# A change to a kernel

A Trainium2 kernel in Tile. Each change is traced through the code before it is run; then its result is given, and at the end why.

## The inputs

From the reference program:

~~~python
kernel_name = 'mk_seq_preln_d1_jaxref_r8_f7b0b5'
_drawn_inputs = setup_inputs
def setup_inputs(seed: int=0):
    np.random.seed(seed)
    _w = jnp.asarray
    def _L0_attn_setup():
        import jax, jax.numpy as jnp
        import numpy as np
        import math
        DIM, NHEAD, WINDOW = (128, 16, 128)
        DK = DIM // NHEAD
        key = jax.random.key(seed)
        k1, k2, k3 = jax.random.split(key, 3)
        x = jax.random.normal(k1, (4, 256, DIM), dtype=jnp.float32)
        w_qkv = jax.random.normal(k2, (3 * DIM, DIM), dtype=jnp.float32) * (1.0 / math.sqrt(DIM))
        w_proj = jax.random.normal(k3, (DIM, DIM), dtype=jnp.float32) * (1.0 / math.sqrt(DIM))
        return {'x': x, 'w_qkv': w_qkv, 'w_proj': w_proj}
    _L0_attn_in = _L0_attn_setup()
    def _L0_ffn_setup():
        import jax, jax.numpy as jnp
        import numpy as np
        TOPK = 8
        BN_EPS = 1e-05
        key = jax.random.key(seed)
        ks = jax.random.split(key, 5)
        b, n, d = (2, 128, 128)
        h, nk, kd = (8, 32, 128)
        ne = nk * nk
        scale = 0.02
        return {'inputs': jax.random.normal(ks[0], (b, n, d), jnp.float32), 'gamma': jnp.ones((d,), jnp.float32), 'beta': jnp.zeros((d,), jnp.float32), 'w_q': jax.random.normal(ks[1], (2 * h * kd, d), jnp.float32) * scale, 'keys': jax.random.normal(ks[2], (h, nk, 2, kd), jnp.float32) * scale, 'key_in': jax.random.normal(ks[3], (ne, d), jnp.float32) * scale, 'key_out': jax.random.normal(ks[4], (ne, d), jnp.float32) * scale}
    _L0_ffn_in = _L0_ffn_setup()
    _d = {'L0_attn_x': _L0_attn_in['x'], 'L0_attn_w_qkv': _L0_attn_in['w_qkv'], 'L0_attn_w_proj': _L0_attn_in['w_proj'], 'L0_ffn_gamma': _L0_ffn_in['gamma'], 'L0_ffn_beta': _L0_ffn_in['beta'], 'L0_ffn_w_q': _L0_ffn_in['w_q'], 'L0_ffn_keys': _L0_ffn_in['keys'], 'L0_ffn_key_in': _L0_ffn_in['key_in'], 'L0_ffn_key_out': _L0_ffn_in['key_out']}
    _x0 = _d['L0_attn_x']
    _d['L0_attn_x'] = jax.random.normal(jax.random.fold_in(jax.random.key(seed), 1), (16, 512, 128), dtype=_x0.dtype)
    del _x0
    return _d
def setup_inputs(seed=0):
    import zlib
    import numpy as np
    out = dict(_drawn_inputs(seed))
    spreads = {'L0_ffn_gamma': (1.0, 0.6), 'L0_ffn_beta': (0.0, 0.8)}
    factors = {'L0_ffn_w_q': 8.0, 'L0_ffn_keys': 8.0, 'L0_ffn_key_in': 8.0, 'L0_ffn_key_out': 8.0}
    for name, (base, spread) in spreads.items():
        noise = np.random.default_rng([zlib.crc32(name.encode()), seed]).standard_normal(out[name].shape)
        drawn = base * np.exp(spread * noise) if base else spread * noise
        out[name] = jnp.asarray(drawn.astype(out[name].dtype))
    for name, factor in factors.items():
        out[name] = (out[name] * factor).astype(out[name].dtype)
    return out
~~~

## The kernel

This version passes the check below.

~~~python
import math
from contextlib import ExitStack
import concourse.bass as bass
import concourse.tile as tile
from concourse import mybir
from concourse._compat import with_exitstack
from concourse.masks import make_identity
F32 = mybir.dt.float32
BF16 = mybir.dt.bfloat16
I32 = mybir.dt.int32
U32 = mybir.dt.uint32
AF = mybir.ActivationFunctionType
ALU = mybir.AluOpType
AX = mybir.AxisListType
PSUM = bass.MemoryType.PSUM
P = 128
EPS = 1e-5
MASKED = 1e9
HIGHEST = 3.4028234663852886e38
LOWEST = -HIGHEST
def bc(ap, axis, n):
    ap = ap.unsqueeze(axis)
    shape = list(ap.shape)
    shape[axis] = n
    return ap.to_broadcast(shape)
def together(*steps):
    steps = list(steps)
    while steps:
        steps = [s for s in steps if next(s, steps) is not steps]
@with_exitstack
def kernel_body(
    ctx: ExitStack,
    tc: tile.TileContext,
    x: bass.AP,
    w_qkv: bass.AP,
    w_proj: bass.AP,
    gamma: bass.AP,
    beta: bass.AP,
    w_q: bass.AP,
    keys: bass.AP,
    key_in: bass.AP,
    key_out: bass.AP,
    out: bass.AP,
):
    nc = tc.nc
    B, T, D = x.shape
    NH = 16
    DK = D // NH
    NQ = T // P
    NG = NH // 4
    H, NK = keys.shape[0], keys.shape[1]
    NE = NK * NK
    NBLK = NE // P
    TOPK = 8
    CH = 4
    NCH = B // CH
    const = ctx.enter_context(tc.tile_pool(name="const", bufs=1))
    keep = ctx.enter_context(tc.tile_pool(name="keep", bufs=1))
    w_qkv_sb = const.tile([P, 3, D], F32, name="w_qkv_sb")
    nc.scalar.dma_start(w_qkv_sb, w_qkv.rearrange("(c o) d -> o c d", o=P))
    w_proj_sb = const.tile([P, D], F32, name="w_proj_sb")
    nc.scalar.dma_start(w_proj_sb, w_proj)
    xs = []
    for b in range(B):
        t = keep.tile([P, NQ, D], F32, name=f"x_{b}")
        nc.sync.dma_start(t, x[b].rearrange("(t p) d -> p t d", p=P))
        xs.append(t)
    gb = const.tile([P, 2], F32, name="gb")
    nc.scalar.dma_start(gb[:, 0:1], gamma.unsqueeze(1))
    nc.scalar.dma_start(gb[:, 1:2], beta.unsqueeze(1))
    key_out_sb = const.tile([P, NBLK, D], F32, name="key_out_sb")
    nc.scalar.dma_start(key_out_sb, key_out.rearrange("(c p) d -> p c d", p=P))
    ident = const.tile([P, P], F32, name="ident")
    make_identity(nc, ident)
    ident_bf = const.tile([P, P], BF16, name="ident_bf")
    nc.vector.tensor_copy(ident_bf, ident)
    eps = const.tile([P, 1], F32, name="eps")
    nc.gpsimd.memset(eps, EPS)
    band_f = const.tile([P, 2, P], F32, name="band_f")
    nc.gpsimd.memset(band_f, 0.0)
    for i, sign in ((0, 1), (1, -1)):
        nc.gpsimd.affine_select(
            out=band_f[:, i], in_=band_f[:, i], compare_op=ALU.is_ge, fill=-MASKED,
            base=0, pattern=[[sign, P]], channel_multiplier=-sign,
        )
    band = const.tile([P, 2, P], BF16, name="band")
    nc.vector.tensor_copy(band, band_f)
    sel = const.tile([P, 2, NK, NK], BF16, name="sel")
    for v in range(2):
        nc.vector.tensor_tensor(
            sel[:, v],
            bc(ident_bf[:, 64 * v : 64 * v + 32], 2, NK),
            bc(ident_bf[:, 64 * v + 32 : 64 * v + 64], 1, NK),
            ALU.add,
        )
    iota_i = const.tile([P, NK, TOPK], I32, name="iota_i")
    nc.gpsimd.iota(iota_i, pattern=[[1, NK], [0, TOPK]], base=0, channel_multiplier=0)
    iota = const.tile([P, NK, TOPK], BF16, name="iota")
    nc.vector.tensor_copy(iota, iota_i)
    rank_i = const.tile([P, H, TOPK], I32, name="rank_i")
    nc.gpsimd.iota(rank_i, pattern=[[0, H], [-1, TOPK]], base=TOPK, channel_multiplier=0)
    rank = const.tile([P, H, TOPK], BF16, name="rank")
    nc.vector.tensor_copy(rank, rank_i)
    wqT = const.tile([P, D], F32, name="wqT")
    wkT = const.tile([P, D], F32, name="wkT")
    wvT = const.tile([P, D], F32, name="wvT")
    wprojT = const.tile([P, D], F32, name="wprojT")
    key_inT = const.tile([P, NE], F32, name="key_inT")
    wsim = const.tile([P, H * 2 * NK], F32, name="wsim")
    with tc.tile_pool(name="prep", bufs=1) as prep, tc.tile_pool(
        name="prep_ps", bufs=2, space=PSUM
    ) as prep_ps:
        wt_ps = prep_ps.tile([P, 4, P], F32, tag="pp", name="wt_ps")
        for c in range(3):
            nc.tensor.transpose(wt_ps[:, c], w_qkv_sb[:, c], ident)
        nc.tensor.transpose(wt_ps[:, 3], w_proj_sb, ident)
        nc.vector.tensor_copy(wqT, wt_ps[:, 0])
        nc.vector.tensor_copy(wkT, wt_ps[:, 1])
        nc.vector.tensor_copy(wvT, wt_ps[:, 2])
        nc.vector.tensor_copy(wprojT, wt_ps[:, 3])
        key_in_sb = prep.tile([P, NBLK, D], F32, name="key_in_sb")
        nc.scalar.dma_start(key_in_sb, key_in.rearrange("(c p) d -> p c d", p=P))
        keys_sb = prep.tile([P, 2, 2, D], F32, name="keys_sb")
        nc.scalar.dma_start(
            keys_sb.rearrange("q c p d -> q c (p d)"),
            keys.rearrange("(c a) k p d -> (a k) c (p d)", c=2),
        )
        w_q_sb = prep.tile([P, 2 * H, D], F32, name="w_q_sb")
        nc.scalar.dma_start(w_q_sb, w_q.rearrange("(c k) d -> k c d", k=P))
        for half in range(2):
            ki_ps = prep_ps.tile([P, 4, P], F32, tag="pp", name=f"ki_ps_{half}")
            for c in range(4):
                nc.tensor.transpose(ki_ps[:, c], key_in_sb[:, 4 * half + c], ident)
            nc.scalar.copy(
                key_inT[:, 512 * half : 512 * half + 512],
                ki_ps.rearrange("p c e -> p (c e)"),
            )
        keysT = prep.tile([P, 2, 2, P], F32, name="keysT")
        kt_ps = prep_ps.tile([P, 4, P], F32, tag="pp", name="kt_ps")
        for c in range(2):
            for s in range(2):
                nc.tensor.transpose(kt_ps[:, 2 * c + s], keys_sb[:, c, s], ident)
        nc.vector.tensor_copy(keysT.rearrange("p c s k -> p (c s) k"), kt_ps)
        ws_ps = prep_ps.tile([P, H * 2 * NK], F32, tag="pp", name="ws_ps")
        for h in range(H):
            for s in range(2):
                col = (2 * h + s) * NK
                nc.tensor.matmul(
                    ws_ps[:, col : col + NK],
                    lhsT=w_q_sb[:, s * H + h],
                    rhs=keysT[:, h // 4, s, (h % 4) * NK : (h % 4 + 1) * NK],
                    start=True,
                    stop=True,
                )
        nc.vector.tensor_copy(wsim, ws_ps)
    far = ctx.enter_context(tc.tile_pool(name="far", bufs=1, space=bass.MemoryType.DRAM))
    xT = [far.tile([P, T], F32, name=f"xT_{b}") for b in range(B)]
    bn_st = keep.tile([P, B, 6], F32, name="bn_st")
    out_v = out.rearrange("b (t p) d -> b p t d", p=P)
    with ExitStack() as at:
        ln = at.enter_context(tc.tile_pool(name="ln", bufs=2))
        fix = at.enter_context(tc.tile_pool(name="fix", bufs=1))
        w2 = at.enter_context(tc.tile_pool(name="w2", bufs=2))
        w3 = at.enter_context(tc.tile_pool(name="w3", bufs=3))
        dr = at.enter_context(tc.tile_pool(name="dr", bufs=2, space=bass.MemoryType.DRAM))
        ps_s = at.enter_context(tc.tile_pool(name="ps_s", bufs=2, space=PSUM))
        ps_e = at.enter_context(tc.tile_pool(name="ps_e", bufs=2, space=PSUM))
        ps_m = at.enter_context(tc.tile_pool(name="ps_m", bufs=2, space=PSUM))
        VW = 32
        vaug = []
        for i in range(3):
            v = fix.tile([P, NQ, NH, VW], F32, name=f"vaug_{i}")
            nc.gpsimd.memset(v, 0.0)
            nc.gpsimd.memset(v[:, :, :, DK : DK + 1], 1.0)
            vaug.append(v)
        NR = 96
        NU, NBUF = B * NG, 6
        qst, kst = [], []
        for i in range(NBUF):
            q = fix.tile([P, 4, T], BF16, name=f"qst_{i}")
            nc.gpsimd.memset(q, 0.0)
            qst.append(q)
            k = fix.tile([P, 4, T], BF16, name=f"kst_{i}")
            nc.vector.memset(k, 1.0)
            kst.append(k)
        pieced = {}
        attns = {}
        def ln_stats(c, name):
            mv = ln.tile([P, CH * NQ, 2], F32, tag=f"mv{name}", name=f"mv{name}_{c}")
            for i in range(CH * NQ):
                st = ln.tile([P, 6], F32, tag="st", name=f"st{name}_{c}_{i}", bufs=4)
                nc.vector.bn_stats(st, xs[c * CH + i // NQ][:, i % NQ])
                nc.vector.bn_aggr(mv[:, i], st)
            rstd = ln.tile([P, CH * NQ], F32, tag=f"rs{name}", name=f"rs{name}_{c}")
            nc.scalar.activation(rstd, mv[:, :, 1], AF.Sqrt, bias=eps)
            nc.vector.reciprocal(rstd, rstd)
            return mv, rstd
        def normalised_T(b, mv, rstd, dst, tag):
            xn = w2.tile([P, NQ, D], F32, tag="xn", name=f"{tag}_{b}")
            for t in range(NQ):
                i = (b % CH) * NQ + t
                nc.vector.tensor_scalar(
                    xn[:, t], xs[b][:, t], mv[:, i, 0:1], rstd[:, i : i + 1],
                    ALU.subtract, ALU.mult,
                )
            ps = ps_m.tile([P, NQ, P], F32, tag="m", name=f"{tag}_ps_{b}")
            for t in range(NQ):
                nc.tensor.transpose(ps[:, t], xn[:, t], ident)
            nc.scalar.copy(dst, ps.rearrange("p t q -> p (t q)"))
        def pieces(full, dst, n):
            rest = w2.tile([P, T], F32, tag="rest", name=f"rest_{n}")
            nc.gpsimd.tensor_copy(dst[:, 0], full)
            nc.gpsimd.tensor_tensor(rest, full, dst[:, 0], ALU.subtract)
            nc.gpsimd.tensor_copy(dst[:, 1], rest)
            nc.gpsimd.tensor_tensor(dst[:, 2], rest, dst[:, 1], ALU.subtract)
        def prepare(b, mv, rstd):
            xnT = w2.tile([P, T], F32, tag="xnT", name=f"xnT_{b}")
            normalised_T(b, mv, rstd, xnT, "xn")
            yield
            yield
            for what, w in (("q", wqT), ("k", wkT)):
                ps = ps_m.tile([P, T], F32, tag="m", name=f"{what}_ps_{b}")
                nc.tensor.matmul(ps, lhsT=w, rhs=xnT, start=True, stop=True)
                full = w2.tile([P, T], F32, tag="full", name=f"{what}f_{b}")
                nc.scalar.mul(full, ps, 1.0 / math.sqrt(DK) if what == "q" else 1.0)
                yield
                yield
                pc = w2.tile([P, 3, T], BF16, tag="pc", name=f"{what}p_{b}")
                pieces(full, pc, f"{what}_{b}")
                via = dr.tile([3, P, T], BF16, tag=f"{what}v", name=f"{what}v_{b}")
                nc.sync.dma_start(via.rearrange("s c t -> c s t"), pc)
                pieced[what, b] = via
                yield
            va = vaug[b % 3]
            v_ps = ps_m.tile([P, NQ, NH, DK], F32, tag="m", name=f"v_ps_{b}")
            for t in range(NQ):
                nc.tensor.matmul(
                    v_ps[:, t].rearrange("p h k -> p (h k)"),
                    lhsT=xnT[:, t * P : (t + 1) * P], rhs=wvT, start=True, stop=True,
                )
            nc.vector.tensor_copy(va[:, :, :, 0:DK], v_ps)
            yield
        def lay(n):
            b, g = divmod(n, NG)
            for what, st in (("q", qst[n % NBUF]), ("k", kst[n % NBUF])):
                src = pieced[what, b].rearrange("s (h d) t -> s d h t", d=DK)
                for i in range(3):
                    for j in range(3):
                        r = (3 * i + j) * DK
                        nc.sync.dma_start(
                            st[r : r + DK], src[i if what == "q" else j, :, 4 * g : 4 * g + 4]
                        )
        def near(t):
            return [u for u in (t - 1, t, t + 1) if 0 <= u < NQ]
        def greatest(n):
            q, k = qst[n % NBUF], kst[n % NBUF]
            top = w2.tile([P, NQ, 4], F32, tag="mx", name=f"mx_{n}")
            for t in range(NQ):
                us = near(t)
                k0, w = us[0] * P, len(us) * P
                for h in range(4):
                    s_ps = ps_s.tile([P, 3, P], F32, tag="s", name=f"s_ps_{n}_{t}_{h}")
                    nc.tensor.matmul(
                        s_ps[:, 0:3:2] if len(us) == 3 else s_ps[:, int(t == 0)],
                        lhsT=ident_bf, rhs=band if len(us) == 3 else band[:, int(t == 0)],
                        start=True, stop=False, skip_group_check=True,
                    )
                    s = s_ps.rearrange("p u k -> p (u k)")[:, 0:w]
                    nc.tensor.matmul(
                        s, lhsT=q[0:NR, h, t * P : (t + 1) * P], rhs=k[0:NR, h, k0 : k0 + w],
                        start=False, stop=True, skip_group_check=True,
                    )
                    nc.vector.tensor_reduce(top[:, t, h : h + 1], s, AX.X, ALU.max)
                yield
            mp = w2.tile([P, NQ, 3, 4], BF16, tag="mp", name=f"mp_{n}")
            rest = w2.tile([P, NQ, 4], F32, tag="mr", name=f"mr_{n}")
            nc.vector.tensor_scalar_mul(mp[:, :, 0], top, -1.0)
            nc.vector.scalar_tensor_tensor(
                rest, top, -1.0, mp[:, :, 0], ALU.mult, ALU.subtract
            )
            nc.vector.tensor_copy(mp[:, :, 1], rest)
            nc.vector.tensor_tensor(mp[:, :, 2], rest, mp[:, :, 1], ALU.subtract)
            mT_ps = ps_m.tile([12, NQ, P], BF16, tag="m", name=f"mT_ps_{n}")
            for t in range(NQ):
                nc.tensor.transpose(
                    mT_ps[:, t], mp[:, t].rearrange("p s h -> p (s h)"), ident_bf
                )
            mT = w2.tile([12, T], BF16, tag="mT", name=f"mT_{n}")
            nc.scalar.copy(mT, mT_ps.rearrange("r t q -> r (t q)"))
            for i in range(3):
                nc.sync.dma_start(q[NR + i : NR + i + 1], mT[4 * i : 4 * i + 4])
        def attend(n):
            b, g = divmod(n, NG)
            q, k, va = qst[n % NBUF], kst[n % NBUF], vaug[b % 3]
            if g == 0:
                attns[b] = w2.tile([P, NQ, NH, DK], F32, tag="attn", name=f"attn_{b}")
            attn = attns[b]
            o_ps = ps_m.tile([P, T], F32, tag="m", name=f"o_ps_{n}")
            for u in range(NQ):
                ts = near(u)
                q0, w = ts[0] * P, len(ts) * P
                pT = w3.tile([P, 4, 3 * P], F32, tag="pT", name=f"pT_{n}_{u}")
                for pair in range(2):
                    e_ps = ps_e.tile([P, 2, T], F32, tag="e", name=f"e_ps_{n}_{u}_{pair}")
                    for j in range(2):
                        nc.tensor.matmul(
                            e_ps[:, j, 0:w],
                            lhsT=k[:, 2 * pair + j, u * P : (u + 1) * P],
                            rhs=q[:, 2 * pair + j, q0 : q0 + w], start=True, stop=True,
                        )
                    nc.scalar.activation(
                        pT[:, 2 * pair : 2 * pair + 2, 0:w], e_ps[:, :, 0:w], AF.Exp
                    )
                for t in ts:
                    if t != u:
                        side = pT[:, :, (t - ts[0]) * P : (t - ts[0] + 1) * P]
                        sign = 1 if t < u else -1
                        nc.gpsimd.affine_select(
                            out=side, in_=side, compare_op=ALU.is_ge, fill=0.0, base=0,
                            pattern=[[0, 4], [sign, P]], channel_multiplier=-sign,
                        )
                for j in range(4):
                    nc.tensor.matmul(
                        o_ps[32 * j : 32 * j + 32, q0 : q0 + w], lhsT=va[:, u, 4 * g + j],
                        rhs=pT[:, j, 0:w], start=u == 0, stop=u == NQ - 1,
                        skip_group_check=True,
                    )
                yield
            oT = w2.tile([P, T], F32, tag="oT", name=f"oT_{n}")
            nc.scalar.copy(oT, o_ps)
            t_ps = ps_m.tile([P, NQ, 4, VW], F32, tag="m", name=f"t_ps_{n}")
            for t in range(NQ):
                nc.tensor.transpose(
                    t_ps[:, t].rearrange("p j k -> p (j k)"), oT[:, t * P : (t + 1) * P], ident
                )
            rec = w2.tile([P, NQ, 4], F32, tag="rec", name=f"rec_{n}")
            nc.vector.reciprocal(rec, t_ps[:, :, :, DK])
            nc.vector.tensor_tensor(
                attn[:, :, 4 * g : 4 * g + 4], t_ps[:, :, :, 0:DK], bc(rec, 3, DK), ALU.mult
            )
            if g < NG - 1:
                return
            a_ps = ps_m.tile([P, NQ, P], F32, tag="m", name=f"a_ps_{b}")
            for t in range(NQ):
                nc.tensor.transpose(a_ps[:, t], attn[:, t].rearrange("p h k -> p (h k)"), ident)
            aT = w2.tile([P, T], F32, tag="aT", name=f"aT_{b}")
            nc.scalar.copy(aT, a_ps.rearrange("p t q -> p (t q)"))
            y_ps = ps_m.tile([P, NQ, D], F32, tag="m", name=f"y_ps_{b}")
            for t in range(NQ):
                nc.tensor.matmul(
                    y_ps[:, t], lhsT=aT[:, t * P : (t + 1) * P], rhs=wprojT, start=True, stop=True
                )
            nc.vector.tensor_add(xs[b], y_ps, xs[b])
        def second_norm(c):
            mv, rstd = ln_stats(c, "b")
            for b in range(c * CH, (c + 1) * CH):
                t = w2.tile([P, T], F32, tag="xnT", name=f"xiT_{b}")
                normalised_T(b, mv, rstd, t, "xi")
                nc.vector.bn_stats(bn_st[:, b], t)
                nc.sync.dma_start(xT[b], t)
        AHEAD, LAID = 2, 4
        norms = {0: ln_stats(0, "a")}
        preparing = iter(())
        for n in range(-2 * NG, NU):
            b, g = n // NG, n % NG
            if g == 0 and b + 2 < B:
                preparing = prepare(b + 2, *norms[(b + 2) // CH])
            if g == 1 and b % CH == CH - 3 and b > 0 and b // CH + 1 < NCH:
                norms[b // CH + 1] = ln_stats(b // CH + 1, "a")
            steps = []
            if n >= 0:
                steps.append(attend(n))
            if 0 <= n + AHEAD < NU:
                steps.append(greatest(n + AHEAD))
            together(*steps, (x for x, _ in zip(preparing, range(2 if g else 4))))
            if g == NG - 1:
                together(preparing)
            if 0 <= n + LAID < NU:
                lay(n + LAID)
            if g == NG - 1 and b % CH == CH - 2 and b > CH:
                second_norm(b // CH - 1)
        second_norm(NCH - 1)
    bn_mv = const.tile([P, 2], F32, name="bn_mv")
    nc.vector.bn_aggr(bn_mv, bn_st.rearrange("p b s -> p (b s)"))
    bn_a = const.tile([P, 1], F32, name="bn_a")
    nc.scalar.activation(bn_a, bn_mv[:, 1:2], AF.Sqrt, bias=eps)
    nc.vector.reciprocal(bn_a, bn_a)
    nc.vector.tensor_mul(bn_a, bn_a, gb[:, 0:1])
    b1 = ctx.enter_context(tc.tile_pool(name="b1", bufs=1))
    b2 = ctx.enter_context(tc.tile_pool(name="b2", bufs=2))
    b3 = ctx.enter_context(tc.tile_pool(name="b3", bufs=3))
    wp = ctx.enter_context(tc.tile_pool(name="wp", bufs=3))
    ps_d = ctx.enter_context(tc.tile_pool(name="ps_d", bufs=2, space=PSUM))
    ps_w = ctx.enter_context(tc.tile_pool(name="ps_w", bufs=2, space=PSUM))
    ps_x = ctx.enter_context(tc.tile_pool(name="ps_x", bufs=2, space=PSUM))
    RUNS = ((0, 1, 8, 0), (1, 1, 4, 8), (2, 2, 2, 12), (4, 4, 1, 16))
    NC = 20
    NPAIR = H // 2
    PROD = 2
    HP = P // 2
    half_8 = const.tile([P, 1], F32, name="half_8")
    nc.gpsimd.memset(half_8, TOPK + 0.5)
    never = const.tile([P, P], BF16, name="never")
    nc.vector.tensor_scalar_mul(never, ident, -(2.0**40))
    def begin(b):
        xt = b2.tile([P, T], F32, tag="xt", name=f"xt_{b}")
        nc.sync.dma_start(xt, xT[b])
        xb = b2.tile([P, T], F32, tag="xb", name=f"xb_{b}")
        nc.vector.tensor_scalar(xb, xt, bn_mv[:, 0:1], bn_a, ALU.subtract, ALU.mult)
        nc.scalar.activation(xb, xb, AF.Identity, bias=gb[:, 1:2])
        pcs = []
        for c in range(PROD, NPAIR):
            s_ps = ps_x.tile([P, T], F32, tag="x", name=f"simT_ps_{b}_{c}")
            nc.tensor.matmul(
                s_ps, lhsT=wsim[:, c * P : (c + 1) * P], rhs=xb, start=True, stop=True
            )
            full = b2.tile([P, T], F32, tag="full", name=f"simT_{b}_{c}")
            nc.scalar.copy(full, s_ps)
            pc = b3.tile([P, 3, T], BF16, tag=f"pc{c}", name=f"pc_{b}_{c}")
            rest = b2.tile([P, T], F32, tag="rest", name=f"rest_{b}_{c}")
            nc.gpsimd.tensor_copy(pc[:, 0], full)
            nc.gpsimd.tensor_tensor(rest, full, pc[:, 0], ALU.subtract)
            nc.gpsimd.tensor_copy(pc[:, 1], rest)
            nc.gpsimd.tensor_tensor(pc[:, 2], rest, pc[:, 1], ALU.subtract)
            pcs.append(pc)
        gel = b2.tile([P, NBLK, T], F32, tag="gel", name=f"gel_{b}")
        for c in range(NBLK):
            d_ps = ps_x.tile([P, T], F32, tag="x", name=f"dn_ps_{b}_{c}")
            nc.tensor.matmul(
                d_ps, lhsT=key_inT[:, c * P : (c + 1) * P], rhs=xt, start=True, stop=True
            )
            nc.scalar.activation(gel[:, c], d_ps, AF.Gelu)
        tc.keep_in_program_order(
            nc.scalar.preload_act_table_set("natural_log_exp_and_others")
        )
        o_sb = b2.tile([P, NQ, D], F32, tag="o_sb", name=f"o_sb_{b}")
        return xb, pcs, gel, o_sb
    def routing(b, t, xb, routed):
        n = f"{b}_{t}"
        sim_ps = ps_x.tile([P, 2 * H, NK], F32, tag="x", name=f"sim_ps_{n}")
        nc.tensor.matmul(
            sim_ps.rearrange("p c k -> p (c k)"), lhsT=xb[:, t * P : (t + 1) * P], rhs=wsim,
            start=True, stop=True,
        )
        sim = b2.tile([P, 2 * H, NK], F32, tag="sim", name=f"sim_{n}")
        nc.scalar.copy(sim, sim_ps)
        top = b2.tile([P, 2 * H, TOPK], F32, tag="top", name=f"top_{n}")
        idx = b2.tile([P, 2 * H, TOPK], U32, tag="idx", name=f"idx_{n}")
        yield
        for c in range(2 * H):
            nc.vector.max(top[:, c], sim[:, c])
        top_v = top.rearrange("p (h s) k -> p h s k", s=2)
        cand = b2.tile([P, H, NC], F32, tag="cand", name=f"cand_{n}")
        for a, na, nb, at in RUNS:
            nc.gpsimd.tensor_tensor(
                cand[:, :, at : at + na * nb].rearrange("p h (a b) -> p h a b", b=nb),
                bc(top_v[:, :, 0, a : a + na], 3, nb), bc(top_v[:, :, 1, 0:nb], 2, na), ALU.add,
            )
        yield
        for c in range(2 * H):
            nc.vector.max_index(idx[:, c], top[:, c], sim[:, c])
            if c % 8 == 7:
                yield
        best = b2.tile([P, H, TOPK], F32, tag="best", name=f"best_{n}")
        left = b2.tile([P, H, NC], F32, tag="left", name=f"left_{n}")
        for h in range(H):
            nc.vector.max(best[:, h], cand[:, h])
        z = b2.tile([P, H, TOPK], F32, tag="z", name=f"z_{n}")
        nc.gpsimd.tensor_tensor(z, best, bc(best[:, :, 0], 2, TOPK), ALU.subtract)
        nc.scalar.activation(z, z, AF.Exp)
        zs = b2.tile([P, H], F32, tag="zs", name=f"zs_{n}")
        for h in range(H):
            nc.vector.match_replace(left[:, h], best[:, h], cand[:, h], LOWEST)
        yield
        chosen = b2.tile([P, H, NC], BF16, tag="chosen", name=f"chosen_{n}")
        nc.vector.tensor_single_scalar(chosen, left, LOWEST, ALU.is_equal)
        code = b2.tile([P, H, 2, TOPK], BF16, tag="code", name=f"code_{n}")
        with nc.allow_low_precision(reason="whole numbers up to 8"):
            for a, na, nb, at in RUNS[:3]:
                nc.vector.tensor_reduce(
                    code[:, :, 0, a : a + na],
                    chosen[:, :, at : at + na * nb].rearrange("p h (a b) -> p h a b", b=nb),
                    AX.X, ALU.add,
                )
        a, na, nb, at = RUNS[3]
        nc.gpsimd.tensor_copy(code[:, :, 0, a : a + na], chosen[:, :, at : at + na])
        nc.gpsimd.tensor_copy(code[:, :, 1], rank)
        idx_f = b2.tile([P, 2 * H, TOPK], BF16, tag="idx_f", name=f"idx_f_{n}")
        nc.vector.tensor_copy(idx_f, idx)
        nc.vector.tensor_reduce(zs, z, AX.X, ALU.add)
        nc.scalar.activation(zs, zs, AF.Ln)
        off = b2.tile([P, H, 2], F32, tag="off", name=f"off_{n}")
        nc.gpsimd.tensor_scalar_mul(off, top_v[:, :, :, 0], -1.0)
        nc.gpsimd.tensor_tensor(off[:, :, 0], off[:, :, 0], zs, ALU.subtract)
        both = b2.tile([P, H], F32, tag="both", name=f"both_{n}", bufs=4)
        nc.gpsimd.tensor_tensor(both, off[:, :, 0], off[:, :, 1], ALU.add)
        yield
        ex = b3.tile([P, 4 * PROD, NK], F32, tag="ex", name=f"ex_{n}")
        for c in range(4 * PROD):
            nc.scalar.activation(ex[:, c], sim[:, c], AF.Exp, bias=off[:, c // 2, c % 2 : c % 2 + 1])
        hot = b2.tile([P, 2 * H, NK, TOPK], BF16, tag="hot", name=f"hot_{n}")
        for part in range(2):
            cs = slice(part * H, part * H + H)
            nc.vector.tensor_tensor(hot[:, cs], bc(iota, 1, H), bc(idx_f[:, cs], 2, NK), ALU.is_equal)
            nc.vector.tensor_tensor(
                hot[:, cs], hot[:, cs],
                bc(code.rearrange("p h s a -> p (h s) a")[:, cs], 2, NK), ALU.mult,
            )
            yield
        hot_v = hot.rearrange("p c k a -> p (c k) a")
        kc_ps = ps_x.tile([P, H // 2, P], F32, tag="x", name=f"kc_ps_{n}")
        for c in range(H // 2):
            for a in range(TOPK):
                nc.tensor.matmul(
                    kc_ps[:, c], lhsT=hot_v[:, c * P : (c + 1) * P, a], rhs=ident_bf,
                    start=c == a == 0, stop=c == H // 2 - 1 and a == TOPK - 1,
                    skip_group_check=True,
                )
            if c % 2:
                yield
        kT = b3.tile([P, H // 2, P], BF16, tag="kcT", name=f"kcT_{n}")
        nc.scalar.copy(kT, kc_ps)
        routed.append((ex, both, kT))
    HB = NBLK // 2
    HI = NK // 2
    def experts(b, t, pcs, gel, routed, o_sb):
        ex, both, kT = routed[0]
        n = f"{b}_{t}"
        ts = slice(t * P, t * P + P)
        ex_v = ex.rearrange("p (h s) k -> p h s k", s=2)
        units = []
        for half in range(2):
            for c in range(PROD):
                units += [(half, c), (half, c + PROD)]
        w_ps = {}
        def keyed(ps, c, half, what, start, stop):
            for v in range(2):
                rows = slice(v * HP, v * HP + HP)
                nc.tensor.matmul(
                    ps[:, v], lhsT=what[rows],
                    rhs=sel[rows, v, half * HI : half * HI + HI].rearrange("p i j -> p (i j)"),
                    start=start, stop=stop,
                )
        def first(u):
            half, c = units[u]
            m = f"{n}_{u}"
            d_ps = ps_d.tile([P, 2, 512], F32, tag="d", name=f"d_ps_{m}")
            keyed(d_ps, c, half, kT[:, c], True, True)
            if c >= PROD:
                out = wp.tile([P, 2, 512], BF16, tag="no", name=f"no_{m}")
                nc.scalar.activation(out, d_ps, AF.Relu, bias=half_8, scale=-1.0)
                return out
            e = wp.tile([P, 2, HI, NK], F32, tag="e", name=f"e_{m}")
            for v in range(2):
                h = 2 * c + v
                nc.gpsimd.tensor_tensor(
                    e[:, v], bc(ex_v[:, h, 0, half * HI : half * HI + HI], 2, NK),
                    bc(ex_v[:, h, 1], 1, HI), ALU.mult,
                )
            w = wp.tile([P, 2, 512], F32, tag="w", name=f"w_{m}", bufs=4)
            nc.vector.scalar_tensor_tensor(
                w, d_ps, TOPK + 0.5, e.rearrange("p v i j -> p v (i j)"), ALU.is_gt, ALU.mult
            )
            return w
        def second(u, out):
            half, c = units[u]
            if c < PROD:
                return out
            m = f"{n}_{u}"
            l_ps = ps_d.tile([P, 2, 512], F32, tag="d", name=f"l_ps_{m}")
            for i in range(3):
                keyed(l_ps, c, half, pcs[c - PROD][:, i, ts], i == 0, False)
            w = wp.tile([P, 2, 512], F32, tag="w", name=f"w_{m}", bufs=4)
            for v in range(2):
                nc.tensor.matmul(l_ps[:, v], lhsT=never, rhs=out[:, v], start=False, stop=True)
            for v in range(2):
                h = 2 * c + v
                nc.scalar.activation(w[:, v], l_ps[:, v], AF.Exp, bias=both[:, h : h + 1])
            return w
        def add(u, w):
            half, c = units[u]
            if half not in w_ps:
                w_ps[half] = ps_w.tile([P, HB, P], F32, tag="w", name=f"w_ps_{n}_{half}")
            last = u + 1 == len(units) or units[u + 1][0] != half
            one = u == 0 or units[u - 1][0] != half
            for v in range(2):
                for k in range(HB):
                    nc.tensor.matmul(
                        w_ps[half][:, k], lhsT=w[:, v, k * P : (k + 1) * P], rhs=ident,
                        start=one and v == k == 0, stop=last and v == 1 and k == HB - 1,
                        is_transpose=True, skip_group_check=True,
                    )
            if last:
                ks = slice(half * HB, half * HB + HB)
                nc.vector.tensor_tensor(g[:, ks], w_ps[half], gel[:, ks, ts], ALU.mult)
        g = b2.tile([P, NBLK, P], F32, tag="g", name=f"g_{n}")
        U = len(units)
        one, two = {}, {}
        for u in range(-2, U):
            if 0 <= u + 2 < U:
                one[u + 2] = first(u + 2)
            if 0 <= u + 1 < U:
                two[u + 1] = second(u + 1, one.pop(u + 1))
            if u >= 0:
                add(u, two.pop(u))
            yield
        yield
        up_ps = ps_x.tile([P, D], F32, tag="x", name=f"up_ps_{n}")
        for k in range(NBLK):
            nc.tensor.matmul(
                up_ps, lhsT=g[:, k], rhs=key_out_sb[:, k], start=k == 0, stop=k == NBLK - 1
            )
        yield
        yield
        nc.vector.tensor_add(o_sb[:, t], up_ps, xs[b][:, t])
        if t == NQ - 1:
            nc.sync.dma_start(out_v[b], o_sb)
    AHEAD = 2
    begun, found = {}, {}
    ending = iter(())
    for i in range(B * NQ + AHEAD):
        steps = [ending]
        j = i - AHEAD
        if j >= 0:
            b, t = divmod(j, NQ)
            xb, pcs, gel, o_sb = begun[b]
            ending = experts(b, t, pcs, gel, found.pop(j), o_sb)
            steps.append(x for x, _ in zip(ending, range(4 * PROD * NPAIR // 4 + 2)))
        if i < B * NQ:
            b, t = divmod(i, NQ)
            if t == 0:
                begun[b] = begin(b)
            found[i] = []
            steps.append(routing(b, t, begun[b][0], found[i]))
        together(*steps)
    together(ending)
_INS = [
    "L0_attn_x", "L0_attn_w_qkv", "L0_attn_w_proj", "L0_ffn_gamma", "L0_ffn_beta",
    "L0_ffn_w_q", "L0_ffn_keys", "L0_ffn_key_in", "L0_ffn_key_out",
]
_OUTS = [((16, 512, 128), "float32")]
def kernel(**inputs):
    import numpy as _np
    import concourse.bacc as _bacc
    import concourse.tile as _tile
    from concourse import mybir as _mybir
    from concourse.bass_utils import run_bass_kernel_spmd as _run
    nc = _bacc.Bacc("TRN2", target_bir_lowering=False, num_devices=1)
    arrays, args = {}, []
    for name in _INS:
        a = _np.ascontiguousarray(inputs[name])
        arrays[f"in_{name}_dram"] = a
        args.append(
            nc.dram_tensor(
                f"in_{name}_dram", a.shape, _mybir.dt.from_np(a.dtype), kind="ExternalInput"
            ).ap()
        )
    for i, (shape, dtype) in enumerate(_OUTS):
        dt = _mybir.dt.from_np(_np.dtype(dtype))
        args.append(nc.dram_tensor(f"out_{i}_dram", shape, dt, kind="ExternalOutput").ap())
    with _tile.TileContext(nc) as tc:
        kernel_body(tc, *args)
    r = _run(nc, [arrays], core_ids=[0])
    got = tuple(r.results[0][f"out_{i}_dram"] for i in range(len(_OUTS)))
    return got[0]
~~~

## The check

Each version is built for the chip and then run in the instruction-level simulator with its race detector on. The run must end, and the outputs must be finite and agree with the reference within bounds. A version can fail by a data race, a semaphore race, a deadlock, NaN or inf, wrong values, a read of memory that it has not written, or a refusal by the build. The simulator fills memory that was never written with NaN and refuses most reads of bytes that still belong to an earlier tile. Tile gives a tile its slot at its first write; tiles of one tag take their slots in the order in which the code first writes them, while other ready work may be reordered; a deadlock over slots is found when the kernel is built.

## Change 1, to the kernel above

~~~diff
--- before.py
+++ after.py
@@ -1,5 +1,6 @@
 import math
 from contextlib import ExitStack
+from itertools import chain
 import concourse.bass as bass
 import concourse.tile as tile
 from concourse import mybir
@@ -165,7 +166,12 @@
         dr = at.enter_context(tc.tile_pool(name="dr", bufs=2, space=bass.MemoryType.DRAM))
         ps_s = at.enter_context(tc.tile_pool(name="ps_s", bufs=2, space=PSUM))
         ps_e = at.enter_context(tc.tile_pool(name="ps_e", bufs=2, space=PSUM))
-        ps_m = at.enter_context(tc.tile_pool(name="ps_m", bufs=2, space=PSUM))
+        ps_o = at.enter_context(tc.tile_pool(name="ps_o", bufs=1, space=PSUM))
+        ps_m = at.enter_context(tc.tile_pool(name="ps_m", bufs=1, space=PSUM))
+        def mm(*args, **kw):
+            tc.keep_in_program_order(nc.tensor.matmul(*args, **kw))
+        def tr(out, in_, eye):
+            tc.keep_in_program_order(nc.tensor.transpose(out, in_, eye))
         VW = 32
         vaug = []
         for i in range(3):
@@ -183,18 +189,21 @@
             k = fix.tile([P, 4, T], BF16, name=f"kst_{i}")
             nc.vector.memset(k, 1.0)
             kst.append(k)
-        pieced = {}
-        attns = {}
-        def ln_stats(c, name):
+        pieced, attns, norms = {}, {}, {}
+        tops, probs, outs = {}, {}, {}
+        def ln_stats(c, name, into):
             mv = ln.tile([P, CH * NQ, 2], F32, tag=f"mv{name}", name=f"mv{name}_{c}")
             for i in range(CH * NQ):
                 st = ln.tile([P, 6], F32, tag="st", name=f"st{name}_{c}_{i}", bufs=4)
                 nc.vector.bn_stats(st, xs[c * CH + i // NQ][:, i % NQ])
                 nc.vector.bn_aggr(mv[:, i], st)
+                if i % NQ == NQ - 1:
+                    yield
             rstd = ln.tile([P, CH * NQ], F32, tag=f"rs{name}", name=f"rs{name}_{c}")
             nc.scalar.activation(rstd, mv[:, :, 1], AF.Sqrt, bias=eps)
             nc.vector.reciprocal(rstd, rstd)
-            return mv, rstd
+            into[c] = mv, rstd
+            yield
         def normalised_T(b, mv, rstd, dst, tag):
             xn = w2.tile([P, NQ, D], F32, tag="xn", name=f"{tag}_{b}")
             for t in range(NQ):
@@ -203,42 +212,44 @@
                     xn[:, t], xs[b][:, t], mv[:, i, 0:1], rstd[:, i : i + 1],
                     ALU.subtract, ALU.mult,
                 )
+            yield
             ps = ps_m.tile([P, NQ, P], F32, tag="m", name=f"{tag}_ps_{b}")
             for t in range(NQ):
-                nc.tensor.transpose(ps[:, t], xn[:, t], ident)
+                tr(ps[:, t], xn[:, t], ident)
             nc.scalar.copy(dst, ps.rearrange("p t q -> p (t q)"))
+            yield
         def pieces(full, dst, n):
             rest = w2.tile([P, T], F32, tag="rest", name=f"rest_{n}")
             nc.gpsimd.tensor_copy(dst[:, 0], full)
+            yield
             nc.gpsimd.tensor_tensor(rest, full, dst[:, 0], ALU.subtract)
+            yield
             nc.gpsimd.tensor_copy(dst[:, 1], rest)
+            yield
             nc.gpsimd.tensor_tensor(dst[:, 2], rest, dst[:, 1], ALU.subtract)
-        def prepare(b, mv, rstd):
+            yield
+        def prepare(b):
             xnT = w2.tile([P, T], F32, tag="xnT", name=f"xnT_{b}")
-            normalised_T(b, mv, rstd, xnT, "xn")
-            yield
-            yield
+            yield from normalised_T(b, *norms[b // CH], xnT, "xn")
             for what, w in (("q", wqT), ("k", wkT)):
                 ps = ps_m.tile([P, T], F32, tag="m", name=f"{what}_ps_{b}")
-                nc.tensor.matmul(ps, lhsT=w, rhs=xnT, start=True, stop=True)
+                mm(ps, lhsT=w, rhs=xnT, start=True, stop=True)
                 full = w2.tile([P, T], F32, tag="full", name=f"{what}f_{b}")
                 nc.scalar.mul(full, ps, 1.0 / math.sqrt(DK) if what == "q" else 1.0)
                 yield
-                yield
                 pc = w2.tile([P, 3, T], BF16, tag="pc", name=f"{what}p_{b}")
-                pieces(full, pc, f"{what}_{b}")
+                yield from pieces(full, pc, f"{what}_{b}")
                 via = dr.tile([3, P, T], BF16, tag=f"{what}v", name=f"{what}v_{b}")
                 nc.sync.dma_start(via.rearrange("s c t -> c s t"), pc)
                 pieced[what, b] = via
-                yield
             va = vaug[b % 3]
             v_ps = ps_m.tile([P, NQ, NH, DK], F32, tag="m", name=f"v_ps_{b}")
             for t in range(NQ):
-                nc.tensor.matmul(
+                mm(
                     v_ps[:, t].rearrange("p h k -> p (h k)"),
                     lhsT=xnT[:, t * P : (t + 1) * P], rhs=wvT, start=True, stop=True,
                 )
-            nc.vector.tensor_copy(va[:, :, :, 0:DK], v_ps)
+            nc.scalar.copy(va[:, :, :, 0:DK], v_ps)
             yield
         def lay(n):
             b, g = divmod(n, NG)
@@ -252,134 +263,155 @@
                         )
         def near(t):
             return [u for u in (t - 1, t, t + 1) if 0 <= u < NQ]
-        def greatest(n):
+        def greatest(n, t):
             q, k = qst[n % NBUF], kst[n % NBUF]
-            top = w2.tile([P, NQ, 4], F32, tag="mx", name=f"mx_{n}")
-            for t in range(NQ):
-                us = near(t)
-                k0, w = us[0] * P, len(us) * P
-                for h in range(4):
-                    s_ps = ps_s.tile([P, 3, P], F32, tag="s", name=f"s_ps_{n}_{t}_{h}")
-                    nc.tensor.matmul(
-                        s_ps[:, 0:3:2] if len(us) == 3 else s_ps[:, int(t == 0)],
-                        lhsT=ident_bf, rhs=band if len(us) == 3 else band[:, int(t == 0)],
-                        start=True, stop=False, skip_group_check=True,
-                    )
-                    s = s_ps.rearrange("p u k -> p (u k)")[:, 0:w]
-                    nc.tensor.matmul(
-                        s, lhsT=q[0:NR, h, t * P : (t + 1) * P], rhs=k[0:NR, h, k0 : k0 + w],
-                        start=False, stop=True, skip_group_check=True,
-                    )
-                    nc.vector.tensor_reduce(top[:, t, h : h + 1], s, AX.X, ALU.max)
-                yield
+            if t == 0:
+                tops[n] = w2.tile([P, NQ, 4], F32, tag="mx", name=f"mx_{n}")
+            us = near(t)
+            k0, w = us[0] * P, len(us) * P
+            for h in range(4):
+                s_ps = ps_s.tile([P, 3, P], F32, tag="s", name=f"s_ps_{n}_{t}_{h}")
+                mm(
+                    s_ps[:, 0:3:2] if len(us) == 3 else s_ps[:, int(t == 0)],
+                    lhsT=ident_bf, rhs=band if len(us) == 3 else band[:, int(t == 0)],
+                    start=True, stop=False, skip_group_check=True,
+                )
+                s = s_ps.rearrange("p u k -> p (u k)")[:, 0:w]
+                mm(
+                    s, lhsT=q[0:NR, h, t * P : (t + 1) * P], rhs=k[0:NR, h, k0 : k0 + w],
+                    start=False, stop=True, skip_group_check=True,
+                )
+                nc.vector.tensor_reduce(tops[n][:, t, h : h + 1], s, AX.X, ALU.max)
+        def greatest_pieces(n):
+            top = tops.pop(n)
             mp = w2.tile([P, NQ, 3, 4], BF16, tag="mp", name=f"mp_{n}")
             rest = w2.tile([P, NQ, 4], F32, tag="mr", name=f"mr_{n}")
-            nc.vector.tensor_scalar_mul(mp[:, :, 0], top, -1.0)
-            nc.vector.scalar_tensor_tensor(
-                rest, top, -1.0, mp[:, :, 0], ALU.mult, ALU.subtract
-            )
-            nc.vector.tensor_copy(mp[:, :, 1], rest)
-            nc.vector.tensor_tensor(mp[:, :, 2], rest, mp[:, :, 1], ALU.subtract)
+            nc.gpsimd.tensor_scalar_mul(rest, top, -1.0)
+            nc.gpsimd.tensor_copy(mp[:, :, 0], rest)
+            nc.gpsimd.tensor_tensor(rest, rest, mp[:, :, 0], ALU.subtract)
+            nc.gpsimd.tensor_copy(mp[:, :, 1], rest)
+            nc.gpsimd.tensor_tensor(mp[:, :, 2], rest, mp[:, :, 1], ALU.subtract)
+            tops[n] = mp
+        def greatest_rows(n):
+            mp = tops.pop(n)
             mT_ps = ps_m.tile([12, NQ, P], BF16, tag="m", name=f"mT_ps_{n}")
             for t in range(NQ):
-                nc.tensor.transpose(
-                    mT_ps[:, t], mp[:, t].rearrange("p s h -> p (s h)"), ident_bf
-                )
+                tr(mT_ps[:, t], mp[:, t].rearrange("p s h -> p (s h)"), ident_bf)
             mT = w2.tile([12, T], BF16, tag="mT", name=f"mT_{n}")
             nc.scalar.copy(mT, mT_ps.rearrange("r t q -> r (t q)"))
             for i in range(3):
-                nc.sync.dma_start(q[NR + i : NR + i + 1], mT[4 * i : 4 * i + 4])
-        def attend(n):
+                nc.sync.dma_start(qst[n % NBUF][NR + i : NR + i + 1], mT[4 * i : 4 * i + 4])
+        def exponentials(n, u):
+            q, k = qst[n % NBUF], kst[n % NBUF]
+            ts = near(u)
+            q0, w = ts[0] * P, len(ts) * P
+            pT = w3.tile([P, 4, 3 * P], F32, tag="pT", name=f"pT_{n}_{u}")
+            for pair in range(2):
+                e_ps = ps_e.tile([P, 2, T], F32, tag="e", name=f"e_ps_{n}_{u}_{pair}")
+                for j in range(2):
+                    mm(
+                        e_ps[:, j, 0:w], lhsT=k[:, 2 * pair + j, u * P : (u + 1) * P],
+                        rhs=q[:, 2 * pair + j, q0 : q0 + w], start=True, stop=True,
+                    )
+                nc.scalar.activation(
+                    pT[:, 2 * pair : 2 * pair + 2, 0:w], e_ps[:, :, 0:w], AF.Exp
+                )
+            for t in ts:
+                if t != u:
+                    side = pT[:, :, (t - ts[0]) * P : (t - ts[0] + 1) * P]
+                    sign = 1 if t < u else -1
+                    nc.gpsimd.affine_select(
+                        out=side, in_=side, compare_op=ALU.is_ge, fill=0.0, base=0,
+                        pattern=[[0, 4], [sign, P]], channel_multiplier=-sign,
+                    )
+            probs[n, u] = pT
+        def weigh(n, u):
             b, g = divmod(n, NG)
-            q, k, va = qst[n % NBUF], kst[n % NBUF], vaug[b % 3]
+            ts = near(u)
+            q0, w = ts[0] * P, len(ts) * P
+            pT = probs.pop((n, u))
+            if u == 0:
+                outs[n] = ps_o.tile([P, T], F32, tag="o", name=f"o_ps_{n}")
+            for j in range(4):
+                mm(
+                    outs[n][32 * j : 32 * j + 32, q0 : q0 + w], lhsT=vaug[b % 3][:, u, 4 * g + j],
+                    rhs=pT[:, j, 0:w], start=u == 0, stop=u == NQ - 1, skip_group_check=True,
+                )
+            if u == NQ - 1:
+                oT = w2.tile([P, T], F32, tag="oT", name=f"oT_{n}")
+                nc.scalar.copy(oT, outs[n])
+                outs[n] = oT
+        def divide(n):
+            b, g = divmod(n, NG)
+            oT = outs.pop(n)
             if g == 0:
                 attns[b] = w2.tile([P, NQ, NH, DK], F32, tag="attn", name=f"attn_{b}")
-            attn = attns[b]
-            o_ps = ps_m.tile([P, T], F32, tag="m", name=f"o_ps_{n}")
-            for u in range(NQ):
-                ts = near(u)
-                q0, w = ts[0] * P, len(ts) * P
-                pT = w3.tile([P, 4, 3 * P], F32, tag="pT", name=f"pT_{n}_{u}")
-                for pair in range(2):
-                    e_ps = ps_e.tile([P, 2, T], F32, tag="e", name=f"e_ps_{n}_{u}_{pair}")
-                    for j in range(2):
-                        nc.tensor.matmul(
-                            e_ps[:, j, 0:w],
-                            lhsT=k[:, 2 * pair + j, u * P : (u + 1) * P],
-                            rhs=q[:, 2 * pair + j, q0 : q0 + w], start=True, stop=True,
-                        )
-                    nc.scalar.activation(
-                        pT[:, 2 * pair : 2 * pair + 2, 0:w], e_ps[:, :, 0:w], AF.Exp
-                    )
-                for t in ts:
-                    if t != u:
-                        side = pT[:, :, (t - ts[0]) * P : (t - ts[0] + 1) * P]
-                        sign = 1 if t < u else -1
-                        nc.gpsimd.affine_select(
-                            out=side, in_=side, compare_op=ALU.is_ge, fill=0.0, base=0,
-                            pattern=[[0, 4], [sign, P]], channel_multiplier=-sign,
-                        )
-                for j in range(4):
-                    nc.tensor.matmul(
-                        o_ps[32 * j : 32 * j + 32, q0 : q0 + w], lhsT=va[:, u, 4 * g + j],
-                        rhs=pT[:, j, 0:w], start=u == 0, stop=u == NQ - 1,
-                        skip_group_check=True,
-                    )
-                yield
-            oT = w2.tile([P, T], F32, tag="oT", name=f"oT_{n}")
-            nc.scalar.copy(oT, o_ps)
             t_ps = ps_m.tile([P, NQ, 4, VW], F32, tag="m", name=f"t_ps_{n}")
             for t in range(NQ):
-                nc.tensor.transpose(
-                    t_ps[:, t].rearrange("p j k -> p (j k)"), oT[:, t * P : (t + 1) * P], ident
-                )
+                tr(t_ps[:, t].rearrange("p j k -> p (j k)"), oT[:, t * P : (t + 1) * P], ident)
             rec = w2.tile([P, NQ, 4], F32, tag="rec", name=f"rec_{n}")
             nc.vector.reciprocal(rec, t_ps[:, :, :, DK])
             nc.vector.tensor_tensor(
-                attn[:, :, 4 * g : 4 * g + 4], t_ps[:, :, :, 0:DK], bc(rec, 3, DK), ALU.mult
-            )
-            if g < NG - 1:
-                return
+                attns[b][:, :, 4 * g : 4 * g + 4], t_ps[:, :, :, 0:DK], bc(rec, 3, DK), ALU.mult
+            )
+        def project(b):
+            attn = attns.pop(b)
             a_ps = ps_m.tile([P, NQ, P], F32, tag="m", name=f"a_ps_{b}")
             for t in range(NQ):
-                nc.tensor.transpose(a_ps[:, t], attn[:, t].rearrange("p h k -> p (h k)"), ident)
+                tr(a_ps[:, t], attn[:, t].rearrange("p h k -> p (h k)"), ident)
             aT = w2.tile([P, T], F32, tag="aT", name=f"aT_{b}")
             nc.scalar.copy(aT, a_ps.rearrange("p t q -> p (t q)"))
+            yield
             y_ps = ps_m.tile([P, NQ, D], F32, tag="m", name=f"y_ps_{b}")
             for t in range(NQ):
-                nc.tensor.matmul(
-                    y_ps[:, t], lhsT=aT[:, t * P : (t + 1) * P], rhs=wprojT, start=True, stop=True
-                )
+                mm(y_ps[:, t], lhsT=aT[:, t * P : (t + 1) * P], rhs=wprojT, start=True, stop=True)
             nc.vector.tensor_add(xs[b], y_ps, xs[b])
         def second_norm(c):
-            mv, rstd = ln_stats(c, "b")
+            into = {}
+            yield from ln_stats(c, "b", into)
             for b in range(c * CH, (c + 1) * CH):
-                t = w2.tile([P, T], F32, tag="xnT", name=f"xiT_{b}")
-                normalised_T(b, mv, rstd, t, "xi")
+                t = w2.tile([P, T], F32, tag="xiT", name=f"xiT_{b}")
+                yield from normalised_T(b, *into[c], t, "xi")
                 nc.vector.bn_stats(bn_st[:, b], t)
                 nc.sync.dma_start(xT[b], t)
         AHEAD, LAID = 2, 4
-        norms = {0: ln_stats(0, "a")}
-        preparing = iter(())
-        for n in range(-2 * NG, NU):
-            b, g = n // NG, n % NG
-            if g == 0 and b + 2 < B:
-                preparing = prepare(b + 2, *norms[(b + 2) // CH])
-            if g == 1 and b % CH == CH - 3 and b > 0 and b // CH + 1 < NCH:
-                norms[b // CH + 1] = ln_stats(b // CH + 1, "a")
-            steps = []
-            if n >= 0:
-                steps.append(attend(n))
+        for _ in ln_stats(0, "a", norms):
+            pass
+        preparing, beside, ending = iter(()), iter(()), iter(())
+        for s in range(-2 * NG * NQ, (NU + 1) * NQ):
+            n, u = divmod(s, NQ)
+            b, g = divmod(n, NG)
+            if g == u == 0 and b + 2 < B:
+                preparing = prepare(b + 2)
+            if u == 0 and g == 1 and b >= 0 and b % CH == 1 and b // CH + 1 < NCH:
+                beside = chain(beside, ln_stats(b // CH + 1, "a", norms))
+            if u == 0 and g == 2 and b % CH == 0 and b >= CH:
+                beside = chain(beside, second_norm(b // CH - 1))
             if 0 <= n + AHEAD < NU:
-                steps.append(greatest(n + AHEAD))
-            together(*steps, (x for x, _ in zip(preparing, range(2 if g else 4))))
-            if g == NG - 1:
-                together(preparing)
-            if 0 <= n + LAID < NU:
+                greatest(n + AHEAD, u)
+            if 0 <= n < NU:
+                exponentials(n, u)
+            if 0 <= s - 1 < NU * NQ:
+                weigh(*divmod(s - 1, NQ))
+            if u == 0 and 0 <= n + AHEAD - 1 < NU:
+                greatest_pieces(n + AHEAD - 1)
+            if u == 1 and 0 <= n + AHEAD - 1 < NU:
+                greatest_rows(n + AHEAD - 1)
+            if u == 1 and 0 <= n - 1 < NU:
+                divide(n - 1)
+                if n % NG == 0:
+                    ending = project(n // NG - 1)
+            elif u > 1:
+                next(ending, None)
+            next(preparing, None)
+            if g == NG - 1 and u == NQ - 1:
+                for _ in preparing:
+                    pass
+            next(beside, None)
+            if u == NQ - 1 and 0 <= n + LAID < NU:
                 lay(n + LAID)
-            if g == NG - 1 and b % CH == CH - 2 and b > CH:
-                second_norm(b // CH - 1)
-        second_norm(NCH - 1)
+        for _ in chain(beside, second_norm(NCH - 1)):
+            pass
     bn_mv = const.tile([P, 2], F32, name="bn_mv")
     nc.vector.bn_aggr(bn_mv, bn_st.rearrange("p b s -> p (b s)"))
     bn_a = const.tile([P, 1], F32, name="bn_a")
~~~

### Trace

1. Hunks in order.
 - Import: `chain`.
 - Pools: `ps_m` goes from `bufs=2` to `bufs=1`, and a new `ps_o` has `bufs=1`. Wrappers `mm` and `tr` put PE work through `tc.keep_in_program_order`.
 - `ln_stats`, `normalised_T`, `pieces` and `prepare` become finer generators. The copy into `va` moves to ScalarE.
 - `greatest` is split into `greatest`, `greatest_pieces` (now on GpSimd, `rest` in place) and `greatest_rows`.
 - `attend` is split into `exponentials`, `weigh`, `divide` and `project`, linked by the dicts `probs`, `outs` and `attns`.
 - `second_norm` becomes a generator with a new tag `xiT`.
 - The driver loops over `s` from -32 to 259, one `(n, u)` per step.

2. PSUM space. `ps_s` has 2 slots of 1536 B, each padded to a bank: 2 banks. `ps_e` has 2 slots of 2*512*4 = 4096 B: 4 banks. `ps_o` takes 1 and `ps_m` takes 1. The total is 8 of 8, so it fits exactly.

3. SBUF space. The new tag `xiT` adds 2*2048 B. Attention totals roughly:
 - const 23.1 KB and keep 33.2 KB;
 - fix 73.7 KB (`vaug` 24576, `qst` 24576, `kst` 24576);
 - ln 0.9 KB;
 - w2 41.5 KB;
 - w3 18.4 KB.

 The sum is about 190.8 KB against 212.9 KB usable, which leaves about 22 KB.

4. Does the single `m` slot deadlock? Each writer is followed by all its readers before any yield or return. `normalised_T` transposes and then runs `nc.scalar.copy(dst, ...)`. q/k use `mm` then `nc.scalar.mul`, and v uses `mm` then `nc.scalar.copy`. `greatest_rows` uses `tr` then copy. `divide` has `tr`, then `reciprocal` and `tensor_tensor`. `project` finishes `a_ps` before its yield and `y_ps` after it. No `m` tile has a reader that comes after the first write of the next one. The PE order imposed by `mm`/`tr` is that same program order, so no cycle forms.

5. `ps_o` with one slot. `weigh(n,0)` makes `o_ps_n`, and `weigh(n,3)` copies it with `nc.scalar.copy(oT, outs[n])`. The next tile comes from `weigh(n+1,0)`, one step later. Accumulation across steps: u=0 starts columns 0:256 in each quadrant j, u=1 writes 0:384, u=2 writes 128:512, and u=3 writes 256:512. The start clears the bank's bits in that quadrant, so columns 256:512 are overwritten on first touch and added to afterwards. The Trainium skill's PSUM page describes exactly this per bank × quadrant. Work interleaved between steps uses other banks, so nothing clears those bits.

6. First score trips. At s=-32, n=-8, b=-2: `prepare(0)` starts, with `norms[0]` filled by the loop before. It has 2 + 5 + 5 + 1 = 13 yields against 16 steps, and it is drained at g=3, u=3 anyway. `lay(0)` runs at n=-4, u=3, and `greatest(0,0)` at n=-2. `greatest(0,3)` comes at n=-2, u=3. `greatest_pieces(0)` runs at n=-1, u=0 and `greatest_rows(0)` at n=-1, u=1. `exponentials(0,0)` is at n=0. Rows 96..98 of `qst[0]` are therefore written before the full-height read.

7. Does tag `mx` run out? At n=-1, u=0, `greatest(1,0)` takes the second slot while `top_0` is live, and `greatest_pieces(0)` then ends `top_0`. `top_2` comes a full n later, so two slots suffice. The dict entry `tops[n]` changes from `top` to `mp` and is popped in `greatest_rows`; keys n and n+1 stay apart.

8. GpSimd arithmetic. `rest=-top`, `mp0=bf16(rest)`, `rest-=mp0`, `mp1=bf16(rest)`, `mp2=rest-mp1`: the same three pieces as before. All operands are SBUF, never PSUM, and every element stays in its own partition, so it stays on its own Q7 core. The new ScalarE read of `v_ps` is from PSUM, which is legal.

9. Middle trip at block 4 (n=16).
 - s=64, u=0: `weigh(15,3)` makes `oT_15`.
 - u=1: `divide(15)`, then `ending = project(3)`.
 - u=2: the first half pops `attns[3]`.
 - u=3: `xs[3]` is updated.

 `second_norm(0)` is queued at n=18, u=0, after that update. `attn_4` is made by `divide(16)` at n=17, u=1. One attention tile is live at a time.

10. Are `norms` ready in time? `ln_stats(1)` is queued at n=5, u=0, sets its entry at its fifth advance, and is needed at n=8. For chunk 2, `second_norm(0)` has 5 + 4*2 = 13 yields starting at n=18. Twelve are used by the end of n=20, and the thirteenth falls at n=21, u=0, where `ln_stats(2)` is chained behind it. That generator sets `norms[2]` by the eighteenth advance, and n=24 begins after 24 advances. Chunk 3 repeats the pattern, and these statistics read `xs` before `project` changes it.

11. Buffer reuse.
 - `lay(n+4)` at u=3 targets slot (n-2)%6, whose exponentials ended two n earlier.
 - `vaug[(b+2)%3]` was last read for batch b-1 by `weigh` at the first step of block b; the new copy follows it in program order, and Tile tracks the WAR.
 - DRAM `qv` for batch b is last read by the `lay` that closed block b-1, before `prepare(b+2)` starts.
 - `pT` has at most two live of three.

12. Could tag `xn` stall when both generators share it? Each holds one tile over one yield, so at most two are live with `bufs=2`. `xnT` and `xiT` no longer share a tag, so a long-held `xnT` cannot starve the second norm. In `ln_stats` the four `st` slots are each consumed at once. `mva` chunk 0 is last read in block 1, before chunk 2 needs the slot.

13. Last trips. `greatest(63)` runs at n=61 and `greatest_pieces(63)`/`greatest_rows(63)` at n=62. At s=256, `weigh(63,3)` runs. At s=257, `divide(63)` runs and 64%4=0 arms `project(15)`. s=258 and s=259 advance it twice, including the `tensor_add` into `xs[15]`. `second_norm(3)` is drained after the loop, so all 16 slices of `bn_st` are written before `bn_aggr`. `second_norm(2)`, queued at n=50, gets 50 advances in the loop, so its tail after the last yield also runs.

14. Names: `ending`, `AHEAD` and `s` are rebound later or kept local, and no closure reads a stale one. `mm` passes the call's result to `keep_in_program_order`, as the passing code does for the table load. That `transpose` also returns a suitable instruction is not printed; nothing shown contradicts it.

15. Weighing: the riskiest new access is the first write to the single `m` slot under forced PE order, with interleaved generators. It closes because each tile is consumed before the next yield, for example by `nc.scalar.copy(dst, ps.rearrange(...))`. The exact fill of 8 banks holds and every stage hand-off is met in time. The forecast is a pass.

Verdict before the run: it passes the check (chance of passing: 90 in 100).

### Result

The version passed the check.

## Why change 1 passed

A near version read memory that it had not written, or went out of bounds:

~~~text
RuntimeError: Attempt to read data for sbuf tensor bn_st_216 (id: 46) accessed memory that's partially uninitialized
~~~

From that version to this one:

~~~diff
--- before.py
+++ after.py
@@ -1,4 +1,5 @@
 import math
 from contextlib import ExitStack
+from itertools import chain
 import concourse.bass as bass
 import concourse.tile as tile
@@ -384,7 +385,7 @@
                 preparing = prepare(b + 2)
             if u == 0 and g == 1 and b >= 0 and b % CH == 1 and b // CH + 1 < NCH:
-                beside = ln_stats(b // CH + 1, "a", norms)
+                beside = chain(beside, ln_stats(b // CH + 1, "a", norms))
             if u == 0 and g == 2 and b % CH == 0 and b >= CH:
-                beside = second_norm(b // CH - 1)
+                beside = chain(beside, second_norm(b // CH - 1))
             if 0 <= n + AHEAD < NU:
                 greatest(n + AHEAD, u)
@@ -410,5 +411,5 @@
             if u == NQ - 1 and 0 <= n + LAID < NU:
                 lay(n + LAID)
-        for _ in second_norm(NCH - 1):
+        for _ in chain(beside, second_norm(NCH - 1)):
             pass
     bn_mv = const.tile([P, 2], F32, name="bn_mv")
~~~

The hand-off to `beside` could most easily have broken. `second_norm(0)` is queued at n=18, u=0 and has 5 + 8 = 13 yields. The driver's `next(beside, None)` advances it once per (n, u) step, so it gets 12 advances by the end of n=20. It then rests at the first yield of `normalised_T` for b=3. At n=21, u=0, `ln_stats(2)` is queued before that step's advance.

In the near version, `beside = ln_stats(...)` dropped the suspended generator. Its transposes, `nc.vector.bn_stats(bn_st[:, b], t)` and the store to `xT[b]` for b=3 were never emitted. By the same count, `second_norm(1)` (queued n=34, replaced n=37) lost b=7. The message names `bn_st` as partially uninitialized. The only read of `bn_st` in the code is `nc.vector.bn_aggr(bn_mv, ...)`, which takes all 16 slices.

Here `beside = chain(beside, ln_stats(...))` keeps the remainder. Advance 13 emits the transposes and the copy. Advance 14 emits the b=3 tail and starts `ln_stats(2)`. `norms[2]` is set by advance 18, at n=22, u=1, before `prepare(8)` needs it at n=24.

The deciding rule comes from the code: a generator that is replaced before it is exhausted, with nothing else left that advances it, emits nothing more. The message confirms the missing write.

On a chip. No chip run of this version is shown, and a pass in the simulator leaves that open.

The trace in hindsight. Step 10 decided it: 13 yields, twelve advances by the end of n=20, and `ln_stats(2)` "chained behind it". It did not spell out that a plain assignment would lose the b=3 tail, but its count shows it.

Step 13 is false in "gets 50 advances in the loop": `second_norm(2)` is queued at n=50, and n=50 to n=64 are 15 trips of 4 steps, so 60 advances. It still finishes.

Step 14 left open what `transpose` returns to `keep_in_program_order`. The result settles that the build accepts it. It also settles that the build finds no deadlock on the single `m` slot, as step 4 argued.

To carry over. When straight-line emission becomes generators advanced one step per trip, count yields against advances up to every reassignment of the variable that holds the generator, and check that the code after its last yield still runs before its writes are read.
